# A change to a kernel

A Trainium2 kernel in raw Bass. Each change is traced through the code before it is run; then its result is given, and at the end why.

## The inputs

From the reference program:

~~~python
kernel_name = 'mk_seq_postln_d1_jaxref_r4_7abe9d'
_drawn_inputs = setup_inputs
def setup_inputs(seed: int=0):
    np.random.seed(seed)
    _w = jnp.asarray
    def _L0_attn_setup():
        import math
        import jax, jax.numpy as jnp
        import numpy as np
        B, T, D_MODEL, N_HEADS = (2, 512, 256, 16)
        HEAD_DIM = D_MODEL // N_HEADS
        def _alibi_slopes(n_heads: int) -> np.ndarray:
            def pow2(n):
                start = 2.0 ** (-(8.0 / n))
                return [start * start ** i for i in range(n)]
            if math.log2(n_heads).is_integer():
                s = pow2(n_heads)
            else:
                cp = 2 ** math.floor(math.log2(n_heads))
                base = pow2(cp)
                extra = pow2(2 * cp)[1::2]
                s = base + extra[:n_heads - cp]
            return np.asarray(s, dtype=np.float32)
        SLOPES = jnp.asarray(_alibi_slopes(N_HEADS))
        key = jax.random.key(seed)
        k1, k2, k3 = jax.random.split(key, 3)
        x = jax.random.normal(k1, (B, T, D_MODEL), dtype=jnp.float32)
        Wqkv = jax.random.normal(k2, (D_MODEL, 3 * D_MODEL), dtype=jnp.float32) * 0.02
        Wout = jax.random.normal(k3, (D_MODEL, D_MODEL), dtype=jnp.float32) * 0.02
        return {'x': x, 'Wqkv': Wqkv, 'Wout': Wout}
    _L0_attn_in = _L0_attn_setup()
    def _L0_ffn_setup():
        import jax, jax.numpy as jnp
        import numpy as np
        DIM = 256
        HIDDEN = 768
        SCALE = 1.0 / 127.0
        def _dequant(w_int, dtype):
            return w_int.astype(dtype) * jnp.asarray(SCALE, dtype)
        key = jax.random.key(seed)
        k_x, k_g, k_u, k_d = jax.random.split(key, 4)
        x = jax.random.normal(k_x, (4, 512, DIM), dtype=jnp.float32)
        w_gate = jax.random.randint(k_g, (HIDDEN, DIM), -127, 128, dtype=jnp.int32)
        w_up = jax.random.randint(k_u, (HIDDEN, DIM), -127, 128, dtype=jnp.int32)
        w_down = jax.random.randint(k_d, (DIM, HIDDEN), -127, 128, dtype=jnp.int32)
        return {'x': x, 'w_gate': w_gate, 'w_up': w_up, 'w_down': w_down}
    _L0_ffn_in = _L0_ffn_setup()
    _d = {'L0_attn_x': _L0_attn_in['x'], 'L0_attn_Wqkv': _L0_attn_in['Wqkv'], 'L0_attn_Wout': _L0_attn_in['Wout'], 'L0_ffn_w_gate': _L0_ffn_in['w_gate'], 'L0_ffn_w_up': _L0_ffn_in['w_up'], 'L0_ffn_w_down': _L0_ffn_in['w_down']}
    _x0 = _d['L0_attn_x']
    _d['L0_attn_x'] = jax.random.normal(jax.random.fold_in(jax.random.key(seed), 1), (32, 512, 256), dtype=_x0.dtype)
    del _x0
    return _d
def setup_inputs(seed=0):
    import zlib
    import numpy as np
    out = dict(_drawn_inputs(seed))
    spreads = {}
    factors = {}
    for name, (base, spread) in spreads.items():
        noise = np.random.default_rng([zlib.crc32(name.encode()), seed]).standard_normal(out[name].shape)
        drawn = base * np.exp(spread * noise) if base else spread * noise
        out[name] = jnp.asarray(drawn.astype(out[name].dtype))
    for name, factor in factors.items():
        out[name] = (out[name] * factor).astype(out[name].dtype)
    return out
~~~

## The kernel

This version passes the check below. Parts that the changes do not touch are left out, as marked.

~~~python
from contextlib import ExitStack
import numpy as np
import concourse.bass as bass
from concourse import mybir
F32 = mybir.dt.float32
F32R = mybir.dt.float32r
BF16 = mybir.dt.bfloat16
I32 = mybir.dt.int32
ALU = mybir.AluOpType
ACT = mybir.ActivationFunctionType
AX = mybir.AxisListType
P = 128
HALF = P // 2
HEADS, HEAD_DIM = 16, 16
UNIT_HEADS = P // HEAD_DIM
UNIT_PAIRS = UNIT_HEADS // 2
GROUP = 4
BANK, BANKS = 512, 8
TILES = 5
SPLIT_ROWS = 3 * HEAD_DIM
ALIBI_ROWS, COARSE_ROWS, MAX_ROWS = 4, 10, 2
PASS1_ROWS = SPLIT_ROWS + ALIBI_ROWS
MAX_ROW = HALF - MAX_ROWS
MASKED = -1.5e38
COARSELY_MASKED = -2.0 ** 100
EPS = 1e-5
W_SCALE = float(np.float32(1.0 / 127.0))
QB2_PARTS, QB0, QB1, QB3, QB2 = 0, 3, 4, 5, 6
MAX_PLANES = 7
PV_PARTS = ((0, 1), (1, 4))
S, F, V = "scores", "first", "pv"
ATTENTION = ((S, 0), (F, 0), (S, 1), (F, 1), (S, 2), (F, 2), (V, -2, 1, 0), (S, 3), (F, 3), (F, 4), (S, 4), (V, -2, 1, 1),
             (F, 5), (S, 5), (F, 6), (S, 6), (F, 7), (V, -1, 0, 0), (V, -1, 0, 1), (S, 7), (F, 8), (S, 8), (F, 9), (S, 9))
NORM_BEHIND = 4
H_BUFFERS = 4
def alibi_slopes():
    start = 2.0 ** (-(8.0 / HEADS))
    return np.asarray([start * start ** i for i in range(HEADS)], dtype=np.float32)
def constants(tokens, scale):
    slopes = alibi_slopes() / np.float32(scale)
    slope_hi = (slopes.view(np.uint32) & np.uint32(0xFFFFF000)).view(np.float32)
    slope_lo = slopes - slope_hi
    position = np.arange(tokens, dtype=np.float32) - tokens // 2
    ones = np.ones(tokens, np.float32)
    rows = np.zeros((ALIBI_ROWS * HEADS + COARSE_ROWS + MAX_ROWS, 2, tokens), np.float32)
    stretch = np.arange(tokens) // -(-tokens // COARSE_ROWS)
    for h in range(HEADS):
        rows[h, 0], rows[h, 1] = slope_hi[h] * ones, position
        rows[HEADS + h, 0], rows[HEADS + h, 1] = slope_lo[h] * ones, position
        rows[2 * HEADS + h, 0], rows[2 * HEADS + h, 1] = position, -slope_hi[h] * ones
        rows[3 * HEADS + h, 0], rows[3 * HEADS + h, 1] = position, -slope_lo[h] * ones
    for s in range(COARSE_ROWS):
        rows[ALIBI_ROWS * HEADS + s, 0] = stretch == s
        rows[ALIBI_ROWS * HEADS + s, 1] = np.where(stretch > s, np.float32(COARSELY_MASKED), np.float32(0))
    rows[ALIBI_ROWS * HEADS + COARSE_ROWS:, 1] = -ones
    identity = np.eye(P, dtype=np.float32)
    stair = np.where(np.arange(HALF)[None, :] > np.arange(HALF)[:, None], np.float32(MASKED), np.float32(0)).astype(np.float32)
    stair[HALF - 1] = MASKED
    turned = np.zeros((2, HALF, P), np.float32)
    turned[0, :, :HALF] = turned[1, :, :HALF] = turned[1, :, HALF:] = np.eye(HALF)
    turned[:, HALF - 1, :] = 0
    turned[1, HALF - 1, :HALF] = 1
    planes = [turned[0], turned[1], np.concatenate([stair, stair], 1)]
    return rows, np.stack([identity] + [np.concatenate([table, table]) for table in planes], 1)
class Plan:
    def __init__(self, batches):
        self.batches, self.units = batches, 2 * batches
        self.order, self.norms_due = [], []
        self.banks, self.before = {}, {}
        self.user, self.used = [None] * BANKS, list(range(-BANKS, 0))
        for w in range(-2, self.units + 4):
            self.attention(w)
            self.rest(w)
    def add(self, *step):
        self.order.append(step)
    def occupy(self, step, banks):
        self.banks[step] = banks
        self.before[step] = list(dict.fromkeys(self.user[i] for i in banks if self.user[i] is not None))
        for i in banks:
            self.user[i], self.used[i] = step, len(self.order)
        self.add(*step)
    def resume(self, step, earlier):
        self.banks[step] = self.banks[earlier]
        for i in self.banks[step]:
            self.user[i], self.used[i] = step, len(self.order)
        self.add(*step)
    def norms(self):
        for step in self.norms_due:
            self.add(*step)
        self.norms_due = []
    def take(self, *step):
        self.occupy(step, [min(range(BANKS), key=lambda i: self.used[i])])
    def by_age(self, pairs):
        return sorted(pairs, key=lambda i: max(self.used[2 * i:2 * i + 2]))
    def has(self, u):
        return 0 <= u < self.units
# ... lines 97 to 124 left out
    def split(self, *step):
        self.take(*step)
        self.add("split_hi", *step)
        self.add("split_lo", *step)
    def transposed(self, what, n):
        for c in range(2):
            self.split(what, n, c)
    def project(self, u, side):
        if self.has(u):
            self.split("project", u, side)
            if side == 1:
                self.add("spread", u)
    def values(self, b):
        for t0 in (0, 2):
            self.take("values", b, t0)
            self.add("values_out", b, t0)
    def turn(self, u, g):
        if self.has(u):
            self.take("turn", u, g)
            self.add("divide", u, g)
    def max_row(self, u):
        if self.has(u):
            self.split("max_row", u)
            self.add("store_max", u)
    def project_out(self, b, t0):
        self.take("out", b, t0)
        self.add("residual1", b, t0)
    def gate_up(self, b, part, tiles):
        for m in tiles:
            self.take("gate_up", b, part, m)
            self.add("tanh", b, part, m)
            self.add("silu", b, part, m)
            if m > 0:
                self.add("split_h", b, part, m - 1)
    def down(self, b, part):
        self.add("split_h", b, part, 5)
        self.take("down", b, part)
        self.add("residual2", b, part)
        self.add("norm2", b, part)
    def rest(self, w):
        k = w // 2
        ffn, part = k - 2, w % 2
# ... lines 167 to 239 left out
    def ffn_weights(self):
        self.add("as_float")
        for which, tiles, parts in ((0, 2, 6), (1, 2, 6), (2, 6, 2)):
            for c in range(tiles):
                for r0 in range(0, parts, 4):
                    self.take("weight", which, c, r0)
                    self.add("weight_out", which, c, r0)
def tally(order, *kinds):
    return {step: i + 1 for i, step in enumerate(s for s in order if s[0] in kinds)}
class Once:
    def __init__(self, engine):
        self.engine, self.reached = engine, {}
    def wait_ge(self, sem, value):
        if value > self.reached.get(sem.name, 0):
            self.reached[sem.name] = value
            self.engine.wait_ge(sem, value)
def build(nc, x, w_qkv, w_out, w_gate, w_up, w_down, edge_rows, squares, out):
    batches, tokens, dim = x.shape
# ... lines 258 to 266 left out
    order = plan.order
# ... lines 268 to 277 left out
    with ExitStack() as ctx:
        def sb(name, shape, dt=F32):
            return ctx.enter_context(nc.sbuf_tensor(name, shape, dt))
        def ps(name, shape, dt=F32):
            return ctx.enter_context(nc.psum_tensor(name, shape, dt))
        def sem(name):
            return ctx.enter_context(nc.semaphore(name))
        wqkv_hi, wqkv_lo = sb("wqkv_hi", [P, kd, 3 * dim], F32R), sb("wqkv_lo", [P, kd, 3 * dim], F32R)
        wout_hi, wout_lo = sb("wout_hi", [P, kd, dim], F32R), sb("wout_lo", [P, kd, dim], F32R)
# ... lines 287 to 291 left out
        q_rows = [sb(f"q_rows{i}", [P, UNIT_PAIRS, tokens], F32R) for i in range(2)]
        k_rows = [sb(f"k_rows{i}", [P, UNIT_PAIRS, tokens], F32R) for i in range(2)]
# ... lines 294 to 299 left out
        max_hi, max_lo = sb("max_hi", [UNIT_HEADS, tokens], F32R), sb("max_lo", [UNIT_HEADS, tokens], F32R)
        pv_t = [sb(f"pv_t{i}", [P, tokens]) for i in range(2)]
        rden = [sb(f"rden{i}", [P, blocks, GROUP]) for i in range(2)]
        attn = [sb(f"attn{i}", [P, blocks, dim]) for i in range(2)]
        attn_hi, attn_lo = sb("attn_hi", [P, kd, tokens], F32R), sb("attn_lo", [P, kd, tokens], F32R)
        x1 = [sb(f"x1_{i}", [P, blocks, dim]) for i in range(2)]
        x1t_hi, x1t_lo = sb("x1t_hi", [P, kd, tokens], F32R), sb("x1t_lo", [P, kd, tokens], F32R)
        stats1, moments1 = sb("stats1", [P, blocks, 6]), sb("moments1", [P, blocks, 2])
        stats2, moments2 = sb("stats2", [P, 2, 6]), [sb(f"moments2_{i}", [P, 2, 2]) for i in range(2)]
        var1, mean1, rstd1 = sb("var1", [P, blocks]), sb("mean1", [P, blocks]), sb("rstd1", [P, blocks])
        var2, mean2, rstd2 = sb("var2", [P, 2]), sb("mean2", [P, 2]), sb("rstd2", [P, 2])
        h_fulls = sb("h_fulls", [P, H_BUFFERS, half_tokens])
        h_full = [h_fulls[:, i, :] for i in range(H_BUFFERS)]
        h_hi, h_lo = sb("h_hi", [P, kh, half_tokens], F32R), sb("h_lo", [P, kh, half_tokens], F32R)
        results = sb("results", [P, 2, 2, dim])
        result = [results[:, i, :, :] for i in range(2)]
        bounce = nc.dram_tensor("bounce", [2, 4, HEAD_DIM, UNIT_PAIRS, 2, tokens], F32, kind="Internal").ap()
        edge_copy = nc.dram_tensor("edge_copy", list(edge_rows.shape), F32, kind="Internal").ap()
        pairs = [ps(f"pair{i}", [P, 2, BANK]) for i in range(BANKS // 2)]
        def bank_of(step):
            i = plan.banks[step][0]
            return pairs[i // 2][:, i % 2, :]
        def pair_of(step):
            return pairs[plan.banks[step][0] // 2]
        s_const, s_edge_copied, s_edge = sem("s_const"), sem("s_edge_copied"), [sem(f"s_edge{i}") for i in range(2)]
        s_qkv_in, s_out_in, s_ffn_in = sem("s_qkv_in"), sem("s_out_in"), sem("s_ffn_in")
        s_x, s_x1_in = sem("s_x"), [sem(f"s_x1_in{i}") for i in range(2)]
        s_gathered = [sem(f"s_gathered{i}") for i in range(2)]
        s_bounced = [sem(f"s_bounced{i}") for i in range(2)]
        s_max_stored = [sem(f"s_max_stored{i}") for i in range(2)]
        s_result_out = [sem(f"s_result_out{i}") for i in range(2)]
        s_work, s_first, s_scores, s_pv = sem("s_work"), sem("s_first"), sem("s_scores"), sem("s_pv")
        s_hi, s_values, s_exp, s_pv_copy, s_tanh, s_weight = (sem(n) for n in ("s_hi", "s_values", "s_exp", "s_pv_copy", "s_tanh", "s_weight"))
        s_lo, s_row_max, s_combine, s_divide, s_rden = (sem(n) for n in ("s_lo", "s_row_max", "s_combine", "s_divide", "s_rden"))
        s_silu_half, s_silu, s_ready, s_split_w, s_float = (sem(n) for n in ("s_silu_half", "s_silu", "s_ready", "s_split_w", "s_float"))
        s_residual1, s_stats1, s_moments1 = sem("s_residual1"), sem("s_stats1"), sem("s_moments1")
        s_residual2, s_stats2, s_moments2 = sem("s_residual2"), sem("s_stats2"), sem("s_moments2")
        s_select, s_h_hi, s_split_h = sem("s_select"), sem("s_h_hi"), sem("s_split_h")
        s_var1, s_rstd1, s_norm1, s_var2, s_rstd2, s_norm2 = (sem(n) for n in ("s_var1", "s_rstd1", "s_norm1", "s_var2", "s_rstd2", "s_norm2"))
        edge_fills, gathers, stores = 8, 8, 4
        CONSTS_READY, AS_FLOAT = 6, 6
        def flat(buffer, first, size):
            dims = " ".join("abc"[:len(buffer.shape) - 1])
            return buffer[:].rearrange(f"p {dims} -> p ({dims})")[:, first:first + size]
        raw_qkv = flat(probs[0], 0, kd * 3 * dim).rearrange("p (k n) -> p k n", k=kd)
        raw_out = flat(probs[0], kd * 3 * dim, kd * dim).rearrange("p (k n) -> p k n", k=kd)
        gate_f = [(0, x1[0][:, :, :]), (4, x1[1][:, 0:2, :])]
        up_f = [(0, x1[1][:, 2:4, :]), (2, attn[1][:, :, :])]
        down_f = [flat(h_fulls, 0, hidden), flat(results, 0, hidden)]
        squares_sb = flat(x1[0], 0, 4 * P).rearrange("p (s n) -> p s n", n=P)
        split_tiles = {
            "x": lambda n, c: (P, xt_hi[:, c, :], xt_lo[:, c, :]),
            "attn": lambda n, c: (P, attn_hi[:, c, :], attn_lo[:, c, :]),
            "x1": lambda n, c: (P, x1t_hi[:, c, :], x1t_lo[:, c, :]),
            "project": lambda u, side: (P, staged_hi[:, side, :], staged_lo[:, side, :]),
            "max_row": lambda u: (UNIT_HEADS, max_hi[:, :], max_lo[:, :]),
        }
# ... lines 357 to 376 left out
        block = ctx.enter_context(nc.Block())
        @block.sync
        def _(sync):
            e = Once(sync)
            sync.dma_start(x_sb[:, :, :], x[0].rearrange("(t p) d -> p t d", p=P)).then_inc(s_x, 16)
            sync.dma_start(squares_sb, squares).then_inc(s_const, 16)
            sync.dma_start(edge_copy, edge_rows).then_inc(s_edge_copied, 16)
            sync.dma_start(raw_qkv, w_qkv.rearrange("(k p) n -> p k n", p=P)).then_inc(s_qkv_in, 16)
            sync.dma_start(raw_out, w_out.rearrange("(k p) n -> p k n", p=P)).then_inc(s_out_in, 16)
            for step in order:
                kind, key = step[0], step[1:]
                if kind == "load_x":
                    n, = key
                    e.wait_ge(s_work, n_work["x", n - 1, 1])
                    sync.dma_start(x_sb[:, :, :], x[n].rearrange("(t p) d -> p t d", p=P)).then_inc(s_x, 16)
                elif kind == "load_residual":
                    m, = key
                    if m >= 2:
                        e.wait_ge(s_residual2, n_residual2["residual2", m - 2, 1])
                    else:
                        e.wait_ge(s_weight, weights_turned)
                    sync.dma_start(x1[m % 2][:, :, :], x[m].rearrange("(t p) d -> p t d", p=P)).then_inc(s_x1_in[m % 2], 16)
                elif kind == "load_ffn_weights":
                    e.wait_ge(s_ready, CONSTS_READY)
                    for source, blocks_in in ((w_gate, gate_f), (w_up, up_f)):
                        for r0, target in blocks_in:
                            n = target.shape[1]
                            sync.dma_start(target.bitcast(I32), source[r0 * P:(r0 + n) * P, :].rearrange("(t p) n -> p t n", p=P)).then_inc(s_ffn_in, 16)
                    for c, target in enumerate(down_f):
                        sync.dma_start(target.bitcast(I32), w_down[c * P:(c + 1) * P, :]).then_inc(s_ffn_in, 16)
                elif kind == "spread":
                    u, = key
                    z = u % 2
                    e.wait_ge(s_hi, n_hi["split_hi", "project", u, 1])
                    e.wait_ge(s_lo, n_lo["split_lo", "project", u, 1])
                    if u >= 2:
                        e.wait_ge(s_gathered[z], (u // 2) * 16 * gathers)
                    for n, (source, side) in enumerate(((staged_hi, 0), (staged_lo, 0), (staged_hi, 1), (staged_lo, 1))):
                        sync.dma_start(bounce[z, n].rearrange("d p s t -> (p s) d t"), source[:, side, :].bitcast(F32)).then_inc(s_bounced[z], 16)
                elif kind == "gather":
                    u, = key
                    z = u % 2
                    e.wait_ge(s_bounced[z], (u // 2 + 1) * 16 * 4)
                    if u >= 2:
                        e.wait_ge(s_scores, n_scores["scores", u - 2, 2 * TILES - 1])
                    for s in range(2):
                        for rows, r0, n0, n in ((q_rows[z], 0, 0, 2), (k_rows[z], 0, 2, 1), (k_rows[z], 1, 2, 2), (q_rows[z], 2, 0, 1)):
                            r = s * HALF + r0 * HEAD_DIM
                            sync.dma_start(rows[r:r + n * HEAD_DIM, :, :].bitcast(F32),
                                           bounce[z, n0:n0 + n, :, :, s, :].rearrange("n d p t -> (n d) p t")).then_inc(s_gathered[z], 16)
                elif kind == "store_max":
                    u, = key
                    e.wait_ge(s_hi, n_hi["split_hi", "max_row", u])
                    e.wait_ge(s_lo, n_lo["split_lo", "max_row", u])
                    for r, source in enumerate((max_hi, max_lo)):
                        for s in range(2):
                            row = s * HALF + MAX_ROW + r
                            sync.dma_start(q_rows[u % 2][row:row + 1, :, :].bitcast(F32),
                                           source[s * UNIT_PAIRS:(s + 1) * UNIT_PAIRS, :].bitcast(F32)).then_inc(s_max_stored[u % 2], 16)
                elif kind == "norm2":
                    b, part = key
                    e.wait_ge(s_norm2, 2 * n_norm2[step])
                    sync.dma_start(out[b, part * 2 * P:(part + 1) * 2 * P, :].rearrange("(t p) d -> p t d", p=P),
                                   result[part][:, :, :]).then_inc(s_result_out[part], 16)
            for part in range(2):
                sync.wait_ge(s_result_out[part], 16 * batches)
        @block.tensor
        def _(tensor):
            e = Once(tensor)
            def mm(o, lhs, rhs, start, stop, **kw):
                return tensor.matmul(o, lhs, rhs, start=start, stop=stop, skip_group_check=True, **kw)
            def turn(o, i):
                return tensor.transpose(o, i, ident[0:i.shape[0], 0:i.shape[0]])
            def both(o, lhs, rhs, start, stop):
                for s in range(2):
                    made = mm(o(s), lhs(s * HALF), rhs(s * HALF), start, stop, tile_position=(s * HALF, 0))
                return made
            for step in order:
# ... lines 455 to 457 left out
                if kind in ("x", "attn", "x1"):
                    n, c = key
                    bank = bank_of(step)
                    if kind == "x":
                        e.wait_ge(s_ready, CONSTS_READY)
                        e.wait_ge(s_x, 16 * (n + 1))
                        source = x_sb
                    elif kind == "attn":
                        e.wait_ge(s_divide, n_divide["divide", 2 * n + 1, 1])
                        source = attn[n % 2]
                    else:
                        e.wait_ge(s_norm1, blocks * (n + 1))
                        source = x1[n % 2]
                    for t in range(blocks):
                        made = turn(bank[:, t * P:(t + 1) * P], source[:, t, c * P:(c + 1) * P])
                    made.then_inc(s_work, 1)
                elif kind == "project":
                    u, side = key
                    bank = bank_of(step)
                    col = side * dim + (u % 2) * P
                    e.wait_ge(s_lo, n_lo["split_lo", "x", u // 2, 1])
                    e.wait_ge(s_split_w, 2 * (u % 2 + 1))
                    terms = [(w, xx, c) for w, xx in ((wqkv_hi, xt_hi), (wqkv_hi, xt_lo), (wqkv_lo, xt_hi)) for c in range(kd)]
                    for n, (w, xx, c) in enumerate(terms):
                        made = mm(bank, w[:, c, col:col + P], xx[:, c, :], n == 0, n == 5)
                    made.then_inc(s_work, 1)
                elif kind == "values":
                    b, t0 = key
                    bank = bank_of(step)
                    e.wait_ge(s_lo, n_lo["split_lo", "x", b, 1])
                    e.wait_ge(s_split_w, 2 * 3)
                    terms = [(w, xx, c) for w, xx in ((wqkv_hi, xt_hi), (wqkv_lo, xt_hi), (wqkv_hi, xt_lo)) for c in range(kd)]
                    for t in range(2):
                        for n, (w, xx, c) in enumerate(terms):
                            made = mm(bank[:, t * dim:(t + 1) * dim], xx[:, c, (t0 + t) * P:(t0 + t + 1) * P],
                                      w[:, c, 2 * dim:3 * dim], n == 0, n == 5)
                    made.then_inc(s_work, 1)
                elif kind == "first":
                    u, i = key
                    q, k = q_rows[u % 2], k_rows[u % 2]
                    pair = pair_of(step)
                    g, tile = i // TILES, i % TILES
                    e.wait_ge(s_edge[u % 2], 16 * edge_fills)
                    e.wait_ge(s_gathered[u % 2], (u // 2 + 1) * 16 * gathers)
                    def rows(buffer, p, c0, n):
                        return lambda r: buffer[r:r + PASS1_ROWS, p, c0:c0 + n]
                    halves = pair[:, :, :].rearrange("p s (b c n) -> p s b c n", b=blocks, c=2)
# ... lines 505 to 531 left out
                elif kind == "scores":
# ... lines 533 to 535 left out
                    g, tile = i // TILES, i % TILES
                    e.wait_ge(s_max_stored[u % 2], (u // 2 + 1) * 16 * stores)
                    def block_rows(p, j, c0):
                        return both(lambda s: pair[:, s, c0:c0 + tokens - j * P], lambda r: k[r:r + HALF, p, j * P:(j + 1) * P],
                                    lambda r: q[r:r + HALF, p, j * P:tokens], True, True)
# ... lines 541 to 549 left out
                elif kind == "pv":
# ... lines 551 to 555 left out
                    for j in range(*PV_PARTS[part]):
                        for h in range(GROUP):
# ... lines 558 to 562 left out
                            else:
                                weights = probs[g][:, 2 * p + 1, s, (0 if j == 1 else 3 * P):(3 * P if j == 1 else 4 * P)]
                            made = mm(bank[32 * h:32 * h + 32, j * P:tokens], v_ones[b % 2][:, j, hf * UNIT_HEADS + g * GROUP + h, :],
                                      weights, j == 0, j == blocks - 1, tile_position=(0, 32 * h))
                    made.then_inc(s_pv, 1)
# ... lines 568 to 572 left out
                        made = turn(bank[:, t * P:(t + 1) * P], pv_t[g][:, t * P:(t + 1) * P])
                    made.then_inc(s_work, 1)
                elif kind == "out":
                    b, t0 = key
                    bank = bank_of(step)
                    e.wait_ge(s_lo, n_lo["split_lo", "attn", b, 1])
                    e.wait_ge(s_split_w, 2 * 4)
                    terms = [(w, a, c) for w, a in ((wout_hi, attn_hi), (wout_lo, attn_hi), (wout_hi, attn_lo)) for c in range(kd)]
                    for t in range(2):
                        for n, (w, a, c) in enumerate(terms):
                            made = mm(bank[:, t * dim:(t + 1) * dim], a[:, c, (t0 + t) * P:(t0 + t + 1) * P],
                                      w[:, c, :], n == 0, n == 5)
                    made.then_inc(s_work, 1)
                elif kind == "gate_up":
# ... lines 587 to 590 left out
                    e.wait_ge(s_weight, weights_turned)
                    for g, w in enumerate((wgate_t, wup_t)):
                        for n, (xx, c) in enumerate((xx, c) for xx in (x1t_hi, x1t_lo) for c in range(kd)):
                            made = mm(bank[:, g * half_tokens:(g + 1) * half_tokens], w[:, c, m * P:(m + 1) * P],
# ... lines 595 to 606 left out
                elif kind == "weight":
                    which, c, r0 = key
                    bank = bank_of(step)
                    e.wait_ge(s_float, AS_FLOAT)
                    if which == 2:
                        rows_of = down_f
# ... lines 613 to 618 left out
        def _(scalar):
            e = Once(scalar)
            for step in order:
                kind, key = step[0], step[1:]
                if kind == "split_hi":
# ... lines 624 to 631 left out
                    if what == "project" and i >= 1:
                        e.wait_ge(s_bounced[(i - 1) % 2], ((i - 1) // 2 + 1) * 16 * 4)
                    if what == "attn" and i >= 1:
                        e.wait_ge(s_work, n_work["out", i - 1, 2])
                    if what == "x1" and i >= 1:
                        e.wait_ge(s_work, n_work["gate_up", i - 1, 1, kh - 1])
                    if what == "max_row" and i >= 1:
                        e.wait_ge(s_max_stored[(i - 1) % 2], ((i - 1) // 2 + 1) * 16 * stores)
                    scalar.activation(hi, bank[0:rows, :], ACT.Copy).then_inc(s_hi, 1)
                elif kind == "values_out":
                    b, t0 = key
                    bank = bank_of(("values", b, t0))
                    e.wait_ge(s_work, n_work["values", b, t0])
                    if b >= 2:
                        e.wait_ge(s_pv, n_pv["pv", 2 * b - 3, 1, 1])
                    scalar.activation(v_ones[b % 2][:, t0:t0 + 2, :, 0:HEAD_DIM],
                                      bank.rearrange("p (t h d) -> p t h d", t=2, d=HEAD_DIM), ACT.Copy).then_inc(s_values, 1)
                elif kind == "exp":
                    u, i = key
                    g, tile = i // TILES, i % TILES
                    pair = pair_of(("scores", u, i))
                    e.wait_ge(s_scores, n_scores["scores", u, i])
                    if u >= 1:
                        e.wait_ge(s_pv, n_pv["pv", u - 1, g, 1])
                    elif g == 0:
                        e.wait_ge(s_split_w, 2 * 4)
                    scalar.activation(probs[g][:, tile, :, :], pair[:, :, :], ACT.Exp, scale=scale).then_inc(s_exp, 1)
                elif kind == "pv_copy":
                    u, g = key
                    bank = bank_of(("pv", u, g, 1))
                    e.wait_ge(s_pv, n_pv["pv", u, g, 1])
                    if u >= 1:
# ... lines 664 to 673 left out
                elif kind == "split_h":
                    b, part, m = key
                    e.wait_ge(s_silu, n_silu["silu", b, part, m])
                    if (b, part) != (0, 0):
                        before = ("down", b, 0) if part else ("down", b - 1, 1)
                        e.wait_ge(s_work, n_work[before])
                    scalar.activation(h_hi[:, m, :], h_full[(n_split_h[step] - 1) % H_BUFFERS][:, :], ACT.Copy).then_inc(s_h_hi, 1)
                elif kind == "fill_edges":
                    z, = key
                    e.wait_ge(s_edge_copied, 16)
                    for rows, side in ((q_rows[z], 0), (k_rows[z], 1)):
                        for s in range(2):
                            r, c = s * HALF + SPLIT_ROWS, s * HALF + SPLIT_ROWS + ALIBI_ROWS
                            alibi = edge_copy[0:ALIBI_ROWS * HEADS, side, :].rearrange("(r h) t -> r h t", h=HEADS)
                            coarse = edge_copy[ALIBI_ROWS * HEADS:, side, :]
                            wide = bass.AP(tensor=coarse.tensor, offset=coarse.offset,
                                           ap=[list(coarse.ap[0]), [0, UNIT_PAIRS], list(coarse.ap[1])])
                            scalar.dma_start(rows[r:c, :, :].bitcast(F32),
                                             alibi[:, z * UNIT_HEADS + s:(z + 1) * UNIT_HEADS:2, :]).then_inc(s_edge[z], 16)
                            scalar.dma_start(rows[c:(s + 1) * HALF, :, :].bitcast(F32), wide).then_inc(s_edge[z], 16)
                elif kind == "weight_out":
                    which, c, r0 = key
                    target, parts = ((wgate_t, kh), (wup_t, kh), (wdown_t, kd))[which]
                    n = min(4, parts - r0)
                    bank = bank_of(("weight", which, c, r0))
                    e.wait_ge(s_work, n_work["weight", which, c, r0])
                    scalar.activation(target[:, c, r0 * P:(r0 + n) * P], bank[:, 0:n * P], ACT.Copy).then_inc(s_weight, 1)
        @block.vector
        def _(vector):
            e = Once(vector)
            vector.memset(minus_half[:, :], -0.5).then_inc(s_ready, 1)
            vector.memset(v_ones[0][:, :, :, HEAD_DIM:], 1.0).then_inc(s_ready, 1)
            vector.memset(v_ones[1][:, :, :, HEAD_DIM:], 1.0).then_inc(s_ready, 1)
            e.wait_ge(s_const, 16)
            vector.tensor_copy(ident[:, :], squares_sb[:, 0, :]).then_inc(s_ready, 1)
            vector.tensor_copy(turned[:, :, :], squares_sb[:, 1:3, :]).then_inc(s_ready, 1)
            vector.tensor_copy(stair[:, :, :], squares_sb[:, 3, :].rearrange("p (b n) -> p b n", b=2)).then_inc(s_ready, 1)
            rden_made = silu_halves = 0
            for step in order:
                kind, key = step[0], step[1:]
                if kind == "split_lo":
                    rows, hi, lo = split_tiles[key[0]](*key[1:])
                    bank = bank_of(key)
                    e.wait_ge(s_hi, n_hi[("split_hi",) + key])
                    vector.tensor_tensor(lo, bank[0:rows, :], hi.bitcast(F32), ALU.subtract).then_inc(s_lo, 1)
                elif kind == "row_max":
                    u, i = key
# ... lines 721 to 730 left out
                    elif tile % 2 == 0:
                        vector.tensor_reduce(maxima[:, QB3, :, p], pair[:, :, :], AX.X, ALU.max).then_inc(s_row_max, 1)
                    else:
                        vector.tensor_reduce(maxima[:, QB2_PARTS:QB0 + 1, :, p].rearrange("p b s -> p s b"),
# ... lines 735 to 741 left out
                elif kind == "divide":
# ... lines 743 to 747 left out
                    if u >= 1:
                        e.wait_ge(s_divide, n_divide["divide", u - 1, g])
                    vector.reciprocal(rden[g][:, :, :], halves[:, :, :, HEAD_DIM]).then_inc(s_rden, 1)
                    rden_made += 1
                    e.wait_ge(s_rden, rden_made)
# ... lines 753 to 759 left out
                    o = attn[b % 2][:, :, c0:c0 + GROUP * HEAD_DIM].rearrange("p t (h d) -> p t h d", d=HEAD_DIM)
                    vector.tensor_tensor(o, halves[:, :, :, 0:HEAD_DIM], wide, ALU.mult).then_inc(s_divide, 1)
                elif kind == "residual1":
                    b, t0 = key
# ... lines 764 to 789 left out
                elif kind == "residual2":
# ... lines 791 to 794 left out
                    if b >= 1:
                        e.wait_ge(s_result_out[part], 16 * b)
                        e.wait_ge(s_norm2, 2 * n_norm2["norm2", b - 1, part])
                    vector.scalar_tensor_tensor(result[part][:, :, :], bank.rearrange("p (t d) -> p t d", t=2), W_SCALE,
                                                x1[b % 2][:, t0:t0 + 2, :], ALU.mult, ALU.add).then_inc(s_residual2, 1)
                    e.wait_ge(s_residual2, n_residual2[step])
                    for t in range(2):
                        made = vector.bn_stats(stats2[:, t, :], result[part][:, t, :])
                    made.then_inc(s_stats2, 1)
                    e.wait_ge(s_stats2, n_residual2[step])
                    for t in range(2):
                        made = vector.bn_aggr(moments2[part][:, t, :], stats2[:, t, :])
                    made.then_inc(s_moments2, 1)
                elif kind == "split_w":
                    part, = key
                    if part < 3:
                        e.wait_ge(s_qkv_in, 16)
                        raw, hi, lo = raw_qkv, wqkv_hi[:, :, :], wqkv_lo[:, :, :]
                        if part < 2:
                            raw, hi, lo = (t[:, :, 0:2 * dim].rearrange("p k (s u n) -> p u k s n", s=2, u=2)[:, part] for t in (raw, hi, lo))
                        else:
                            raw, hi, lo = (t[:, :, 2 * dim:3 * dim] for t in (raw, hi, lo))
                    else:
                        e.wait_ge(s_out_in, 16)
                        raw, hi, lo = raw_out, wout_hi[:, :, :], wout_lo[:, :, :]
                    vector.tensor_copy(hi, raw).then_inc(s_split_w, 1)
                    e.wait_ge(s_split_w, 2 * part + 1)
                    vector.tensor_tensor(lo, raw, hi.bitcast(F32), ALU.subtract).then_inc(s_split_w, 1)
                elif kind == "as_float":
                    e.wait_ge(s_ffn_in, 16 * AS_FLOAT)
                    for target in [t for r, t in gate_f + up_f] + down_f:
                        vector.tensor_copy(target, target.bitcast(I32)).then_inc(s_float, 1)
        @block.gpsimd
        def _(pool):
            e = Once(pool)
            for step in order:
# ... lines 831 to 845 left out
                elif kind == "split_h":
                    b, part, m = key
                    e.wait_ge(s_h_hi, n_split_h[step])
                    pool.tensor_tensor(h_lo[:, m, :], h_full[(n_split_h[step] - 1) % H_BUFFERS][:, :],
                                       h_hi[:, m, :].bitcast(F32), ALU.subtract).then_inc(s_split_h, 1)
                elif kind == "norm1":
                    b, t0 = key
# ... lines 853 to 874 left out
_INS = ["L0_attn_x", "L0_attn_Wqkv", "L0_attn_Wout", "L0_ffn_w_gate", "L0_ffn_w_up", "L0_ffn_w_down"]
def kernel(**inputs):
# ... lines 877 to 882 left out
    for name, a in named:
        arrays[name] = a
        args.append(nc.dram_tensor(name, a.shape, mybir.dt.from_np(a.dtype), kind="ExternalInput").ap())
    out = nc.dram_tensor("out", inputs["L0_attn_x"].shape, F32, kind="ExternalOutput").ap()
# ... lines 887 to 889 left out
~~~

## The check

Each version is built for the chip and then run in the instruction-level simulator with its race detector on. The run must end, and the outputs must be finite and agree with the reference within bounds. A version can fail by a data race, a semaphore race, a deadlock, NaN or inf, wrong values, a read of memory that it has not written, or a refusal by the build. The simulator fills memory that was never written with NaN and refuses most reads of bytes that still belong to an earlier tile.

## Change 1, to the kernel above

~~~diff
--- before.py
+++ after.py
@@ -17,10 +17,10 @@
 GROUP = 4
 BANK, BANKS = 512, 8
 TILES = 5
-SPLIT_ROWS = 3 * HEAD_DIM
-ALIBI_ROWS, COARSE_ROWS, MAX_ROWS = 4, 10, 2
-PASS1_ROWS = SPLIT_ROWS + ALIBI_ROWS
-MAX_ROW = HALF - MAX_ROWS
+EDGE_ROWS = HALF // 4
+ALIBI_ROWS, COARSE_ROWS = 4, 10
+MAX_LO_ROW, MAX_HI_ROW = HALF - 5, HALF - 1
+PASS1_ROWS = MAX_HI_ROW
 MASKED = -1.5e38
 COARSELY_MASKED = -2.0 ** 100
 EPS = 1e-5
@@ -42,17 +42,18 @@
     slope_lo = slopes - slope_hi
     position = np.arange(tokens, dtype=np.float32) - tokens // 2
     ones = np.ones(tokens, np.float32)
-    rows = np.zeros((ALIBI_ROWS * HEADS + COARSE_ROWS + MAX_ROWS, 2, tokens), np.float32)
+    rows = np.zeros((2, 2, 2, EDGE_ROWS, UNIT_PAIRS, tokens), np.float32)
     stretch = np.arange(tokens) // -(-tokens // COARSE_ROWS)
     for h in range(HEADS):
-        rows[h, 0], rows[h, 1] = slope_hi[h] * ones, position
-        rows[HEADS + h, 0], rows[HEADS + h, 1] = slope_lo[h] * ones, position
-        rows[2 * HEADS + h, 0], rows[2 * HEADS + h, 1] = position, -slope_hi[h] * ones
-        rows[3 * HEADS + h, 0], rows[3 * HEADS + h, 1] = position, -slope_lo[h] * ones
-    for s in range(COARSE_ROWS):
-        rows[ALIBI_ROWS * HEADS + s, 0] = stretch == s
-        rows[ALIBI_ROWS * HEADS + s, 1] = np.where(stretch > s, np.float32(COARSELY_MASKED), np.float32(0))
-    rows[ALIBI_ROWS * HEADS + COARSE_ROWS:, 1] = -ones
+        q, k = (rows[h // UNIT_HEADS, side, h % 2, :, h % UNIT_HEADS // 2] for side in range(2))
+        q[0], k[0] = slope_hi[h] * ones, position
+        q[1], k[1] = slope_lo[h] * ones, position
+        q[2], k[2] = position, -slope_hi[h] * ones
+        q[3], k[3] = position, -slope_lo[h] * ones
+        for s in range(COARSE_ROWS):
+            q[ALIBI_ROWS + s] = stretch == s
+            k[ALIBI_ROWS + s] = np.where(stretch > s, np.float32(COARSELY_MASKED), np.float32(0))
+        k[EDGE_ROWS - 2] = k[EDGE_ROWS - 1] = -ones
     identity = np.eye(P, dtype=np.float32)
     stair = np.where(np.arange(HALF)[None, :] > np.arange(HALF)[:, None], np.float32(MASKED), np.float32(0)).astype(np.float32)
     stair[HALF - 1] = MASKED
@@ -313,7 +314,7 @@
         h_hi, h_lo = sb("h_hi", [P, kh, half_tokens], F32R), sb("h_lo", [P, kh, half_tokens], F32R)
         results = sb("results", [P, 2, 2, dim])
         result = [results[:, i, :, :] for i in range(2)]
-        bounce = nc.dram_tensor("bounce", [2, 4, HEAD_DIM, UNIT_PAIRS, 2, tokens], F32, kind="Internal").ap()
+        bounce = nc.dram_tensor("bounce", [2, 4, P, tokens], F32, kind="Internal").ap()
         edge_copy = nc.dram_tensor("edge_copy", list(edge_rows.shape), F32, kind="Internal").ap()
         pairs = [ps(f"pair{i}", [P, 2, BANK]) for i in range(BANKS // 2)]
         def bank_of(step):
@@ -321,7 +322,7 @@
             return pairs[i // 2][:, i % 2, :]
         def pair_of(step):
             return pairs[plan.banks[step][0] // 2]
-        s_const, s_edge_copied, s_edge = sem("s_const"), sem("s_edge_copied"), [sem(f"s_edge{i}") for i in range(2)]
+        s_const, s_edge_copied, s_edge = sem("s_const"), [sem(f"s_edge_copied{i}") for i in range(2)], [sem(f"s_edge{i}") for i in range(2)]
         s_qkv_in, s_out_in, s_ffn_in = sem("s_qkv_in"), sem("s_out_in"), sem("s_ffn_in")
         s_x, s_x1_in = sem("s_x"), [sem(f"s_x1_in{i}") for i in range(2)]
         s_gathered = [sem(f"s_gathered{i}") for i in range(2)]
@@ -336,8 +337,8 @@
         s_residual2, s_stats2, s_moments2 = sem("s_residual2"), sem("s_stats2"), sem("s_moments2")
         s_select, s_h_hi, s_split_h = sem("s_select"), sem("s_h_hi"), sem("s_split_h")
         s_var1, s_rstd1, s_norm1, s_var2, s_rstd2, s_norm2 = (sem(n) for n in ("s_var1", "s_rstd1", "s_norm1", "s_var2", "s_rstd2", "s_norm2"))
-        edge_fills, gathers, stores = 8, 8, 4
-        CONSTS_READY, AS_FLOAT = 6, 6
+        edge_fills, gathers, stores = 2, 7, 2
+        CONSTS_READY, AS_FLOAT, SPLIT_W = 6, 6, (0, 4, 8, 10, 12)
         def flat(buffer, first, size):
             dims = " ".join("abc"[:len(buffer.shape) - 1])
             return buffer[:].rearrange(f"p {dims} -> p ({dims})")[:, first:first + size]
@@ -380,8 +381,9 @@
             e = Once(sync)
             sync.dma_start(x_sb[:, :, :], x[0].rearrange("(t p) d -> p t d", p=P)).then_inc(s_x, 16)
             sync.dma_start(squares_sb, squares).then_inc(s_const, 16)
-            sync.dma_start(edge_copy, edge_rows).then_inc(s_edge_copied, 16)
             sync.dma_start(raw_qkv, w_qkv.rearrange("(k p) n -> p k n", p=P)).then_inc(s_qkv_in, 16)
+            for z in range(2):
+                sync.dma_start(edge_copy[z], edge_rows[z]).then_inc(s_edge_copied[z], 16)
             sync.dma_start(raw_out, w_out.rearrange("(k p) n -> p k n", p=P)).then_inc(s_out_in, 16)
             for step in order:
                 kind, key = step[0], step[1:]
@@ -412,27 +414,23 @@
                     if u >= 2:
                         e.wait_ge(s_gathered[z], (u // 2) * 16 * gathers)
                     for n, (source, side) in enumerate(((staged_hi, 0), (staged_lo, 0), (staged_hi, 1), (staged_lo, 1))):
-                        sync.dma_start(bounce[z, n].rearrange("d p s t -> (p s) d t"), source[:, side, :].bitcast(F32)).then_inc(s_bounced[z], 16)
+                        sync.dma_start(bounce[z, n], source[:, side, :].bitcast(F32)).then_inc(s_bounced[z], 16)
                 elif kind == "gather":
                     u, = key
                     z = u % 2
                     e.wait_ge(s_bounced[z], (u // 2 + 1) * 16 * 4)
                     if u >= 2:
                         e.wait_ge(s_scores, n_scores["scores", u - 2, 2 * TILES - 1])
-                    for s in range(2):
-                        for rows, r0, n0, n in ((q_rows[z], 0, 0, 2), (k_rows[z], 0, 2, 1), (k_rows[z], 1, 2, 2), (q_rows[z], 2, 0, 1)):
-                            r = s * HALF + r0 * HEAD_DIM
-                            sync.dma_start(rows[r:r + n * HEAD_DIM, :, :].bitcast(F32),
-                                           bounce[z, n0:n0 + n, :, :, s, :].rearrange("n d p t -> (n d) p t")).then_inc(s_gathered[z], 16)
+                    for rows, r, n in ((q_rows[z], 0, 0), (k_rows[z], 0, 2), (q_rows[z], 2, 0), (k_rows[z], 1, 2), (q_rows[z], 1, 1), (k_rows[z], 2, 3)):
+                        sync.dma_start(rows[r::4, :, :].bitcast(F32),
+                                       bounce[z, n].rearrange("(a p) t -> a p t", p=UNIT_PAIRS)).then_inc(s_gathered[z], 16)
+                    sync.dma_start(q_rows[z][MAX_LO_ROW::HALF, :, :].bitcast(F32), edge_copy[z, 0, :, EDGE_ROWS - 2, :, :]).then_inc(s_gathered[z], 16)
                 elif kind == "store_max":
                     u, = key
                     e.wait_ge(s_hi, n_hi["split_hi", "max_row", u])
                     e.wait_ge(s_lo, n_lo["split_lo", "max_row", u])
-                    for r, source in enumerate((max_hi, max_lo)):
-                        for s in range(2):
-                            row = s * HALF + MAX_ROW + r
-                            sync.dma_start(q_rows[u % 2][row:row + 1, :, :].bitcast(F32),
-                                           source[s * UNIT_PAIRS:(s + 1) * UNIT_PAIRS, :].bitcast(F32)).then_inc(s_max_stored[u % 2], 16)
+                    for row, source in ((MAX_HI_ROW, max_hi), (MAX_LO_ROW, max_lo)):
+                        sync.dma_start(q_rows[u % 2][row::HALF, :, :].bitcast(F32), source[:, :].bitcast(F32)).then_inc(s_max_stored[u % 2], 16)
                 elif kind == "norm2":
                     b, part = key
                     e.wait_ge(s_norm2, 2 * n_norm2[step])
@@ -476,7 +474,7 @@
                     bank = bank_of(step)
                     col = side * dim + (u % 2) * P
                     e.wait_ge(s_lo, n_lo["split_lo", "x", u // 2, 1])
-                    e.wait_ge(s_split_w, 2 * (u % 2 + 1))
+                    e.wait_ge(s_split_w, SPLIT_W[u % 2 + 1])
                     terms = [(w, xx, c) for w, xx in ((wqkv_hi, xt_hi), (wqkv_hi, xt_lo), (wqkv_lo, xt_hi)) for c in range(kd)]
                     for n, (w, xx, c) in enumerate(terms):
                         made = mm(bank, w[:, c, col:col + P], xx[:, c, :], n == 0, n == 5)
@@ -485,7 +483,7 @@
                     b, t0 = key
                     bank = bank_of(step)
                     e.wait_ge(s_lo, n_lo["split_lo", "x", b, 1])
-                    e.wait_ge(s_split_w, 2 * 3)
+                    e.wait_ge(s_split_w, SPLIT_W[3])
                     terms = [(w, xx, c) for w, xx in ((wqkv_hi, xt_hi), (wqkv_lo, xt_hi), (wqkv_hi, xt_lo)) for c in range(kd)]
                     for t in range(2):
                         for n, (w, xx, c) in enumerate(terms):
@@ -576,7 +574,7 @@
                     b, t0 = key
                     bank = bank_of(step)
                     e.wait_ge(s_lo, n_lo["split_lo", "attn", b, 1])
-                    e.wait_ge(s_split_w, 2 * 4)
+                    e.wait_ge(s_split_w, SPLIT_W[4])
                     terms = [(w, a, c) for w, a in ((wout_hi, attn_hi), (wout_lo, attn_hi), (wout_hi, attn_lo)) for c in range(kd)]
                     for t in range(2):
                         for n, (w, a, c) in enumerate(terms):
@@ -654,7 +652,7 @@
                     if u >= 1:
                         e.wait_ge(s_pv, n_pv["pv", u - 1, g, 1])
                     elif g == 0:
-                        e.wait_ge(s_split_w, 2 * 4)
+                        e.wait_ge(s_split_w, SPLIT_W[4])
                     scalar.activation(probs[g][:, tile, :, :], pair[:, :, :], ACT.Exp, scale=scale).then_inc(s_exp, 1)
                 elif kind == "pv_copy":
                     u, g = key
@@ -680,17 +678,10 @@
                     scalar.activation(h_hi[:, m, :], h_full[(n_split_h[step] - 1) % H_BUFFERS][:, :], ACT.Copy).then_inc(s_h_hi, 1)
                 elif kind == "fill_edges":
                     z, = key
-                    e.wait_ge(s_edge_copied, 16)
+                    e.wait_ge(s_edge_copied[z], 16)
                     for rows, side in ((q_rows[z], 0), (k_rows[z], 1)):
-                        for s in range(2):
-                            r, c = s * HALF + SPLIT_ROWS, s * HALF + SPLIT_ROWS + ALIBI_ROWS
-                            alibi = edge_copy[0:ALIBI_ROWS * HEADS, side, :].rearrange("(r h) t -> r h t", h=HEADS)
-                            coarse = edge_copy[ALIBI_ROWS * HEADS:, side, :]
-                            wide = bass.AP(tensor=coarse.tensor, offset=coarse.offset,
-                                           ap=[list(coarse.ap[0]), [0, UNIT_PAIRS], list(coarse.ap[1])])
-                            scalar.dma_start(rows[r:c, :, :].bitcast(F32),
-                                             alibi[:, z * UNIT_HEADS + s:(z + 1) * UNIT_HEADS:2, :]).then_inc(s_edge[z], 16)
-                            scalar.dma_start(rows[c:(s + 1) * HALF, :, :].bitcast(F32), wide).then_inc(s_edge[z], 16)
+                        scalar.dma_start(rows[3::4, :, :].bitcast(F32),
+                                         edge_copy[z, side].rearrange("s e p t -> (s e) p t")).then_inc(s_edge[z], 16)
                 elif kind == "weight_out":
                     which, c, r0 = key
                     target, parts = ((wgate_t, kh), (wup_t, kh), (wdown_t, kd))[which]
@@ -807,19 +798,21 @@
                     made.then_inc(s_moments2, 1)
                 elif kind == "split_w":
                     part, = key
-                    if part < 3:
+                    if part < 2:
                         e.wait_ge(s_qkv_in, 16)
-                        raw, hi, lo = raw_qkv, wqkv_hi[:, :, :], wqkv_lo[:, :, :]
-                        if part < 2:
-                            raw, hi, lo = (t[:, :, 0:2 * dim].rearrange("p k (s u n) -> p u k s n", s=2, u=2)[:, part] for t in (raw, hi, lo))
-                        else:
-                            raw, hi, lo = (t[:, :, 2 * dim:3 * dim] for t in (raw, hi, lo))
+                        cuts = [side * dim + part * P for side in range(2)]
+                        raw = [raw_qkv[:, :, c:c + P].rearrange("p k (h a) -> p k a h", h=UNIT_PAIRS) for c in cuts]
+                        hi, lo = ([t[:, :, c:c + P].rearrange("p k (a h) -> p k a h", h=UNIT_PAIRS) for c in cuts] for t in (wqkv_hi, wqkv_lo))
+                    elif part == 2:
+                        raw, hi, lo = ([t[:, :, 2 * dim:3 * dim]] for t in (raw_qkv, wqkv_hi, wqkv_lo))
                     else:
                         e.wait_ge(s_out_in, 16)
-                        raw, hi, lo = raw_out, wout_hi[:, :, :], wout_lo[:, :, :]
-                    vector.tensor_copy(hi, raw).then_inc(s_split_w, 1)
-                    e.wait_ge(s_split_w, 2 * part + 1)
-                    vector.tensor_tensor(lo, raw, hi.bitcast(F32), ALU.subtract).then_inc(s_split_w, 1)
+                        raw, hi, lo = [raw_out], [wout_hi[:, :, :]], [wout_lo[:, :, :]]
+                    for n in range(len(raw)):
+                        vector.tensor_copy(hi[n], raw[n]).then_inc(s_split_w, 1)
+                    e.wait_ge(s_split_w, SPLIT_W[part] + len(raw))
+                    for n in range(len(raw)):
+                        vector.tensor_tensor(lo[n], raw[n], hi[n].bitcast(F32), ALU.subtract).then_inc(s_split_w, 1)
                 elif kind == "as_float":
                     e.wait_ge(s_ffn_in, 16 * AS_FLOAT)
                     for target in [t for r, t in gate_f + up_f] + down_f:
~~~

### Trace

1. The diff, in order.
 - Constants: `SPLIT_ROWS`, `MAX_ROWS`, `MAX_ROW` go. `EDGE_ROWS` = 16, `MAX_LO_ROW` = 59, `MAX_HI_ROW` = 63, `PASS1_ROWS` = 63 (was 52).
 - `constants`: the edge array becomes [2, 2, 2, 16, 4, tokens].
 - `bounce` becomes [2, 4, 128, tokens]; `s_edge_copied` becomes two semaphores.
 - Counts: `edge_fills, gathers, stores = 2, 7, 2`; `SPLIT_W` = (0, 4, 8, 10, 12).
 - Sync prologue: `edge_copy` is loaded per z, after `raw_qkv`.
 - `spread`: plain copies into `bounce[z, n]`; `gather`, `store_max`: strided row sets of `q_rows` and `k_rows`; `gather` gains a write of rows 59 and 123 of `q_rows`.
 - Tensor and scalar: waits move to `SPLIT_W`; `fill_edges` becomes two DMAs per z.
 - `split_w`: Q and K weight columns are permuted, in two pieces per part.

2. Is the column permutation consistent? In a unit, head 2*pair+s and depth d sit at column pair*32 + s*16 + d. `"p k (h a) -> p k a h"` with h = 4 reads a = s*16+d and h = pair, and the target `(a h)` stores it at a*4+pair. So staged partition a*4+p holds pair p, half s = a//16, depth d = a%16. Column 37 (pair 1, s 0, d 5) goes to 5*4+1 = 21. `bounce[z, n].rearrange("(a p) t -> a p t", p=UNIT_PAIRS)` gives a = 5, p = 1, and `rows[r::4]` puts a = 5 at partition r+20. For a = 16 it is r+64, the first of the upper half. Q and K use the same rule.

3. Do the three split terms survive? q takes residue 0 from n=0 (hi), residue 1 from n=1 (lo), residue 2 from n=0. k takes residue 0 from n=2 (hi), residue 1 from n=2, residue 2 from n=3 (lo). The products are hi·hi, lo·hi and hi·lo, as before. Each DMA covers 32 partitions by 4 by 512 on both sides.

4. Counts. `split_w` part 0: copies bring `s_split_w` to 2, the wait is 0+2, subtractions bring 4. Part 1: wait 6, end 8. Part 2: one copy, wait 9, end 10. Part 3: wait 11, end 12. The consumers use `SPLIT_W[u % 2 + 1]` = 4 or 8, `SPLIT_W[3]` = 10 and `SPLIT_W[4]` = 12, which match. Part 2 lost its own `s_qkv_in` wait; the vector engine has already made that wait in part 0 if parts run in ascending order, which the old counts `2 * part + 1` also required. `gather` issues six DMAs in the loop and one after: 7. `fill_edges` issues 2 per z, `store_max` 2 per unit. All agree. The split operands keep the partition dim and three free dims, as the old `p k s n` views did.

5. Edge rows. `rows[3::4]` is 32 partitions; `"s e p t -> (s e) p t"` gives index s*16+e, partition s*64 + 4e + 3. e = 0..3 are alibi, 4..13 coarse, e = 14 row 59, e = 15 row 63. q at e = 14, 15 is zero and k is -1. The numpy index `rows[h // UNIT_HEADS, side, h % 2, :, h % UNIT_HEADS // 2]` is integers and one slice, so it is a view and the assignments land.

6. Does a 63-row pass 1 change the maxima? It now includes the coarse rows and row 59. For an allowed key, the one-hot q row meets a k of 0, so nothing is added. For a key in a later stretch it adds -2^100, beside at most twice -1.5e38, which stays finite. Row 59 of q must be zero while `first` runs, and row 63 is excluded. The lines of `first` after the printed head are left out; the printed `rows` helper takes 63 partitions from r, inside a 64-row half.

7. Row 59 on reuse. `store_max` of unit u-2 puts max_lo there; the new DMA in `gather` for u puts zeros back from `edge_copy[z, 0, :, EDGE_ROWS - 2, :, :]`. For u = 2 it waits for the last `scores` of unit 0, and `scores` waited for `s_max_stored[0]` ≥ 32. The old store has landed and been read. `first` of u = 2 waits `s_gathered[0]` ≥ 2*16*7 = 224. For the last units the same chain holds.

8. Store of the maxima. `q_rows[u % 2][row::HALF, :, :]` is [2, 4, 512]; the source is [8, 512] in order s*4+p. The elements are equal in number and order, and the former [1, 4, 512] from [4, 512] had the same sort of shape difference. The write of row 59 must follow every `first` of u; `max_row` needs the combined maxima of all ten tiles. The attention lines are left out here, but the data flow requires it.

9. Row 59 on first use. For u = 0 the `gather` guard is only `if u >= 2: e.wait_ge(s_scores, ...)`. The new line is outside it and runs for u = 0: `sync.dma_start(q_rows[z][MAX_LO_ROW::HALF, :, :]...)` writes partitions 59 and 123 of `q_rows[0]`. `fill_edges` z = 0 writes `rows[3::4]`, which includes 59 = 3+4*14 and 123 = 3+4*30. Both write the same 8 KiB on each of two partitions. What orders them?
 `fill_edges` is issued by scalar and increments `s_edge[0]` to 32. The sync waits before `gather` 0 are `s_hi` and `s_lo` for the projection and `s_bounced[0]` ≥ 64. None is `s_edge[0]`. Even if scalar issues the fill before the split whose `s_hi` sync awaits, that shows issue, not landing. The Trainium skill's DMA page says that only the completion semaphore at its full count orders a dependent DMA, and nothing orders DMAs across the 16 engines. The printed wait on `s_edge[u % 2]` is in tensor's `first`, which also waits for `s_gathered[0]` ≥ 112, so it comes after both writes and does not separate them. Unit 1 repeats the case on `q_rows[1]`.

10. Could the equality of the bytes excuse it? Both write zeros from the same `edge_copy` entries, so values cannot differ. Yet the check names two unordered accesses to the same memory, and two writes qualify. Before the change, `gather` wrote rows 0–47 of each half and the fill rows 48–63, so no bytes were shared.

11. Who orders the new read of `edge_copy` in `gather`? Sync itself never waits on `s_edge_copied[z]`. Scalar does, in `fill_edges`; if that precedes the projection's `split_hi` on scalar, the later `s_hi` carries the order to sync. The place of `fill_edges` in the order is left out (rest), so this stays open and is not counted.

12. Weighing. Weight permutation, row maps, counts and masks close. The unguarded zeroing of rows 59 and 123 in units 0 and 1, against `fill_edges` on another queue, has no ordering in the printed lines on any schedule. Values would be right, so a data race is the likely first report. What remains doubtful is only whether the detector lets equal writes, or writes well apart in time, go by.

Verdict before the run: it fails with a data race (chance of passing: 27 in 100).

### Result

The version failed with a data race.

~~~text
RaceCondition: Single-core race (core 0)
WRITE(q_rows0) without proper synchronization with prior op WRITE(q_rows0) that updates s_edge0 to 16, but this WRITE only waited on s_edge0 >= 0. Both are SDMA packets (numbered per (queue, engine) ring, over the whole run, in the order their producers registered them): prior is packets on HWDGE queue of Activation (qActDynamicHW) engines 0,1,2,3,4,5,6,7,8,9,10,11,12,13,14,15 (#0 on engine 0); current is packets on HWDGE queue of SP (qSPDynamicHW) engines 0,1 (#16 on engine 0): different DMA queues, and nothing but a waited semaphore orders packets across queues. Remedy: wait the earlier DMA' [cut]
Prior Instruction I-21996 : ACT DMACopy wait:S[s_edge_copied0]>=16 out=[dt.float32@q_rows0_set+6144:[[8192, 32], [1, 2048]]] in=[dt.float32@edge_copy_set:[[2048, 32], [1, 2048]]] queue=qActDynamicHW mode=Copy oob_is_err=True cce_op=AluOpType.bypass single_packet=False ant_dge_precooked=False  update:S[s_edge0]+=16
Current Instruction I-71 :  SP DMACopy out=[dt.float32@q_rows0_set+120832:[[131072, 2], [1, 2048]]] in=[dt.float32@edge_copy_set+28672:[[32768, 2], [1, 2048]]] queue=qSPDynamicHW mode=Copy oob_is_err=True cce_op=AluOpType.bypass single_packet=False ant_dge_precooked=False  update:S[s_gathered0]+=16
~~~

## Trying a fix

Step 9 found this: I-71 is the row-59/123 write of `gather` 0, racing I-21996, the `fill_edges` write of `q_rows0` counted by `s_edge0`. The remedy text is cut. Waiting for both fills before zeroing cures units 0 and 1 and keeps all seven `gathers`.

~~~diff
--- before.py
+++ after.py
@@ -425,4 +425,5 @@
                         sync.dma_start(rows[r::4, :, :].bitcast(F32),
                                        bounce[z, n].rearrange("(a p) t -> a p t", p=UNIT_PAIRS)).then_inc(s_gathered[z], 16)
+                    e.wait_ge(s_edge[z], 16 * edge_fills)
                     sync.dma_start(q_rows[z][MAX_LO_ROW::HALF, :, :].bitcast(F32), edge_copy[z, 0, :, EDGE_ROWS - 2, :, :]).then_inc(s_gathered[z], 16)
                 elif kind == "store_max":
~~~

At `s_edge[z]` 32 both fills have landed, so the zeroing follows them on either buffer. The fills themselves waited for `s_edge_copied[z]`, which also orders the zeroing's read of `edge_copy`. Semaphore totals stay the same. The main risk is a deadlock if `fill_edges` stands after a scalar step that needs later sync work; its place is left out, but it likely comes early. A second hidden fault weighs less. Chance of passing: 85 in 100.

The patched version passed the check.

The pass confirms that the wait orders the zeroing after both fills and that the feared deadlock did not occur; the patched version was not run on a chip. The patch cures the race and keeps the whole change. In units 0 and 1 sync now holds the zeroing, and all its work behind it, until both fills have landed. That `fill_edges` "likely comes early" guessed at left-out lines. By the printed code, issuing the zeroing under `u >= 2` would also do, with the `s_gathered` counts redone; that was not run.

## Why change 1 failed

The deciding rule stands in the message ("nothing but a waited semaphore orders packets across queues") and in the Trainium skill's DMA page, which gives the completion semaphore at its full count as the way to put one DMA after the write of another.

Before the change, `gather` and the fill shared no rows. `store_max` did rewrite filled rows, but its data came from `first`, which had waited for `s_edge[u % 2]`.

On a chip the two writes would also be unordered, but both carry the same zeros from the same `edge_copy` entries, and `first` waits for both semaphores, so the bytes come out equal. The harm is the checker's objection only; a chip was not run.

The trace in hindsight. The verdict before the run was right, and step 9 decided it. Step 10's doubt whether equal bytes would excuse the pair is settled: the checker refuses it.

Steps 6 and 8 rested partly on left-out attention lines. Step 11's question about the read of `edge_copy` rested on the unseen place of `fill_edges`; the added wait on `s_edge[z]` also covers it in the patched version, since the fill itself waits for `s_edge_copied[z]`.

To carry over. When a change makes one DMA rewrite rows that a one-time fill, from the same queue or another, also covers, check that the rewrite is ordered after the fill's full completion count, by the issuing engine's own wait or through a chain of waits, in the first trips too, where reuse guards such as `if u >= 2` do not run.
